# A change to a kernel

A Trainium2 kernel in Tile for eight cores. Each change is traced through the code before it is run; then its result is given, and at the end why.

## The inputs

From the reference program:

~~~python
kernel_name = 'mk_seq_preln_d1_jaxref_r8_f6f91c'
~~~

The reference program's inputs, by name, type and shape, before any split over the cores:

~~~text
L0_attn_x: bfloat16 [16, 256, 128]
L0_attn_Wd_q_w: bfloat16 [128, 64]
L0_attn_Wd_q_b: bfloat16 [64]
L0_attn_Wu_q_w: bfloat16 [64, 128]
L0_attn_Wu_q_b: bfloat16 [128]
L0_attn_Wq_r_w: bfloat16 [64, 128]
L0_attn_Wq_r_b: bfloat16 [128]
L0_attn_Wk_r_w: bfloat16 [128, 128]
L0_attn_Wk_r_b: bfloat16 [128]
L0_attn_Wd_kv_w: bfloat16 [128, 64]
L0_attn_Wd_kv_b: bfloat16 [64]
L0_attn_Wu_k_w: bfloat16 [64, 128]
L0_attn_Wu_k_b: bfloat16 [128]
L0_attn_Wu_v_w: bfloat16 [64, 128]
L0_attn_Wu_v_b: bfloat16 [128]
L0_attn_Wo_w: bfloat16 [128, 128]
L0_attn_Wo_b: bfloat16 [128]
L0_ffn_gate_w: bfloat16 [128, 24]
L0_ffn_gate_b: bfloat16 [24]
L0_ffn_w1: bfloat16 [24, 128, 512]
L0_ffn_b1: bfloat16 [24, 512]
L0_ffn_w2: bfloat16 [24, 512, 128]
L0_ffn_b2: bfloat16 [24, 128]
~~~

## The kernel

This version passes the check below.

~~~python
import numpy as np
import concourse.bass as bass
import concourse.tile as tile
from concourse import mybir
from concourse.replica_groups import get_cc_xor_peer_info
BF = mybir.dt.bfloat16
F32 = mybir.dt.float32
U32 = mybir.dt.uint32
I32 = mybir.dt.int32
F16 = mybir.dt.float16
ACT = mybir.ActivationFunctionType
ALU = mybir.AluOpType
AX = mybir.AxisListType
NE = 24
def input_shard_spec():
    return {"L0_attn_x": (("core_a", "core_b", "hbm"), None, None)}
def _tables():
    import ml_dtypes
    bf = ml_dtypes.bfloat16
    p = np.arange(128)
    ident = np.eye(128, dtype=np.float32)
    bones = (p[:, None] // 8 == p[None, :] // 8).astype(np.float32)
    sel = np.zeros((128, 128), np.float32)
    sel[p % 32 == 0, :] = 1.0
    mask = np.stack([((p // 8) % 4 == j) for j in range(4)], 1).astype(np.float32)
    pos = np.arange(256, dtype=np.float32)[:, None]
    ids = np.arange(64, dtype=np.float32)
    theta = (np.float32(10000.0) ** (-2.0 * ids) / 64).astype(np.float32)
    r = (pos * theta[None]).astype(np.float32)
    order = np.concatenate([np.arange(0, 256, 2), np.arange(1, 256, 2)])
    cos, sin = np.cos(r).T[:, order], np.sin(r).T[:, order]
    cs = np.zeros((128, 2, 256), np.float32)
    cs[0::2, 0] = cos
    cs[1::2, 0] = cos
    cs[0::2, 1] = -sin
    cs[1::2, 1] = sin
    iota = np.tile(np.arange(NE, dtype=np.float32)[None], (128, 1))
    half = np.stack([(p < 64), (p >= 64)], 1).astype(np.float32)
    f32c = np.concatenate([mask, iota, half], 1).astype(np.float32)
    lt = (p[:, None] < p[None, :]).astype(np.float32)
    ones = np.ones((128, 128), np.float32)
    le = np.where(p[:, None] < NE, np.tile(p[:, None].astype(np.float32), (1, 128)), 0.0)
    i64 = np.tile(np.arange(1, 65, dtype=np.float32)[None], (128, 1))
    i64[:, int(CAP):] = -1.0
    i256 = np.tile(np.arange(1, 257, dtype=np.float32)[None], (128, 1))
    i8 = np.tile(np.arange(8, dtype=np.float32)[None], (128, 1))
    rr = np.zeros((128, 4, 12, 4), np.float32)
    rr[:, :, :, 0] = p[:, None, None]
    rr[:, :, :, 1] = 128.0 * np.arange(4)[None, :, None]
    bfa = ident.astype(bf)
    bfc = np.concatenate([bones, lt, ones, le, i64, i256, i8, rr.reshape(128, 192), sel], 1).astype(bf)
    i512 = np.tile(np.arange(512)[None], (128, 1)).astype(np.float16)
    return bfa, bfc, f32c, cs.astype(np.float16), i512
NWARM = 7
SAFE2 = (80.0 * 12.0) ** 2
CAP = 64.0
NV = 6
def moe(nc, tc, cp, wp, d):
    I, lt, ones, le, i64, i256, i8c, half = (d[k] for k in ("I", "lt", "ones", "le", "i64", "i256", "i8c", "half"))
    Rt, cw, M12, Mk, gk, xn2, ident, i512, gates1, b1p, b2p, w1, w2, x1, mine = (d[k] for k in (
        "Rt", "cw", "M12", "Mk", "gk", "xn2", "ident", "i512", "gates1", "b1p", "b2p", "w1", "w2", "x1", "mine"))
    V, T, S, Gp = nc.vector, nc.tensor, nc.scalar, nc.gpsimd
    ENG = mybir.EngineType
    with tc.tile_pool(name="psX", bufs=2, space=bass.MemoryType.PSUM) as psX, \
            tc.tile_pool(name="psH", bufs=3, space=bass.MemoryType.PSUM) as psH, \
            tc.tile_pool(name="psY", bufs=1, space=bass.MemoryType.PSUM) as psY:
        rk1 = cp.tile([128, 4, NE], BF, name="rk1")
        nb = cp.tile([128, 2], F32, name="nb")
        nbm = cp.tile([128, 1 + NE], BF, name="nbm")
        se = cp.tile([128, 2], F32, name="se")
        ntot = cp.tile([128, 1], I32, name="ntot")
        st63 = cp.tile([128, NE], F32, name="st63")
        Eb = cp.tile([128, NV], BF, name="Eb")
        Eb2 = cp.tile([128, NV], BF, name="Eb2")
        eid = cp.tile([1, NV], I32, name="eid")
        v1 = cp.tile([128, 4, NE], F32, name="v1")
        pk = cp.tile([128, 8], F32, name="pk")
        v2 = cp.tile([128, 2, 4, NE], F32, name="v2")
        w1o = cp.tile([128, NV, 512], BF, name="w1o")
        w2o = cp.tile([128, NV, 4, 128], BF, name="w2o")
        Po = cp.tile([128, 8, 256], BF, name="Po")
        Ro = cp.tile([128, 8, 4], BF, name="Ro")
        cwT = cp.tile([128, 4, 128], BF, name="cwT")
        prc = cp.tile([128, 4, NE], F32, name="prc")
        acc = psY.tile([128, 4, 128], F32, tag="acc", name="acc")
        b1v = b1p[:].rearrange("p (f c) -> p c f", c=4)
        w1v = w1[:].rearrange("p e (f c) -> p e c f", c=4)
        w1ov = w1o[:].rearrange("p e (f c) -> p e c f", c=4)
        st = {}
        NC = 7
        R1 = 32 * (NV - 4)
        def build_P(ch):
            Pm = wp.tile([128, 4, 4, 64], BF, tag="Pm", name="Pm", bufs=3)
            st["P", ch] = Pm
            for t in range(4):
                V.tensor_tensor(Pm[:, t], i64[:, None, :].to_broadcast([128, 4, 64]), rk1[:, t, 4 * ch:4 * ch + 4, None].to_broadcast([128, 4, 64]), ALU.is_equal)
        def blocks(k):
            return (64, (2, 2), ident[:, 4 * k:4 * k + 4]) if k < 6 else (32, (4, NV - 4), Eb[:])
        def bias1(k):
            bw, pers, Eh = blocks(k)
            for G in range(2):
                per = pers[G]
                ph = psH.tile([128, per, 4, bw], F32, tag="ph", name="ph")
                st["h", k, G] = ph
                for c in range(4):
                    T.matmul(ph[:, :, c, :], b1v[:, c, :], Eh[:, G * pers[0]:G * pers[0] + per, None].to_broadcast([128, per, bw]), start=(c == 0), stop=True, skip_group_check=True)
        def gather(k):
            px = psX.tile([128, 256], F32, tag="px", name="px")
            st["pi", k] = pi = psY.tile([128, 64], F32, tag="pi", name="pi")
            if k < 6:
                Pf = st["P", k][:].rearrange("p t e r -> p t (e r)")
                for t in range(4):
                    T.matmul(px[:], xn2[:, t, :], Pf[:, t, :], start=(t == 0), stop=(t == 3))
                for G in range(2):
                    for t in range(4):
                        T.matmul(pi[:, 4 * G:4 * G + 4], Pf[:, t, G * 128:(G + 1) * 128], Rt[:, t, 2 * k + G, :], start=(t == 0), stop=(t == 3))
            else:
                for q in range(8):
                    T.matmul(px[:, 0:32 * NV], xn2[:, q % 4, :], Po[:, q, 0:32 * NV], start=(q == 0), stop=(q == 7))
                for G in range(2):
                    for q in range(8):
                        T.matmul(pi[:, 4 * G:4 * G + 3], Po[:, q, G * 128:(G + 1) * 128], Ro[:, q, 0:3], start=(q == 0), stop=(q == 7))
            xg = wp.tile([128, 256], BF, tag="xg", name="xg")
            st["x", k] = xg
            w = 256 if k < 6 else 32 * NV
            S.copy(xg[:, 0:w], px[:, 0:w])
        def info(k):
            pi = st["pi", k]
            n = 4 if k < 6 else 3
            inf = wp.tile([128, 2, 4], F32, tag="inf", name="inf")
            V.tensor_copy(inf[:, :, 0:n], pi[:, 0:8].rearrange("p (g c) -> p g c", g=2)[:, :, 0:n])
            tg = wp.tile([128, 2, 2], F32, tag="tg", name="tg")
            st["tg", k] = tg
            Gp.tensor_tensor(tg[:, 0, :], inf[:, :, 0], inf[:, :, 1], ALU.add)
            if k < 6:
                ga = wp.tile([128, 2, 2], F32, tag="ga", name="ga")
                Gp.tensor_tensor(ga[:], inf[:, :, 2:4], half[:, None, :].to_broadcast([128, 2, 2]), ALU.mult)
                Gp.tensor_tensor(tg[:, 1, :], ga[:, :, 0], ga[:, :, 1], ALU.add)
            else:
                Gp.tensor_copy(tg[:, 1, :], inf[:, :, 2])
        def mm1(k):
            bw, pers, _ = blocks(k)
            for G in range(2):
                ph, per = st["h", k, G], pers[G]
                for i in range(per):
                    for c in range(4):
                        w = w1v[:, 4 * k + G * 2 + i, c, :] if k < 6 else w1ov[:, G * 4 + i, c, :]
                        T.matmul(ph[:, i, c, :], w, st["x", k][:, G * 128 + i * bw:G * 128 + (i + 1) * bw], start=False, stop=True, skip_group_check=True)
                hT = wp.tile([128, per, 4, bw], BF, tag="hT", name="hT", bufs=4)
                S.activation(hT[:], ph[:], ACT.Gelu)
                st["g", k, G] = hT
        def mm2(k):
            bw, pers, _ = blocks(k)
            py = psY.tile([128, 2, 128], F32, tag="py", name="py")
            for G in range(2):
                for c in range(4):
                    for i in range(pers[G]):
                        w = w2[:, 4 * k + G * 2 + i, c, :] if k < 6 else w2o[:, G * 4 + i, c, :]
                        T.matmul(py[i * bw:(i + 1) * bw, G, :], st["g", k, G][:, i, c, :], w, start=(c == 0), stop=(c == 3), tile_position=(0, i * bw), skip_group_check=True)
            yb = wp.tile([128, 2, 128], BF, tag="yb", name="yb")
            st["y", k] = yb
            if k < 6:
                S.copy(yb[:], py[:])
            else:
                S.copy(yb[:, 0], py[:, 0])
                V.tensor_copy(yb[0:R1, 1], py[0:R1, 1])
        def scatter(k):
            tg = st["tg", k]
            for G in range(2):
                C = wp.tile([128, 512], BF, tag="C", name="C", bufs=4)
                V.tensor_scalar(C[:], i512[:], tg[:, 0, G:G + 1], tg[:, 1, G:G + 1], ALU.is_equal, ALU.mult)
                st["C", k, G] = C
        def combine(k):
            for G, t in [(G, t) for G in range(2) for t in range(4)]:
                n = R1 if k == NC - 1 and G else 128
                T.matmul(acc[:, t, :], st["C", k, G][0:n, t * 128:(t + 1) * 128], st["y", k][0:n, G, :], start=False, stop=True, skip_group_check=True)
        with tc.manual_schedule(engines={ENG.PE, ENG.DVE, ENG.Activation, ENG.Pool}):
            bias1(0)
            dummy = cp.tile([128, 1], F32, name="dummy")
            S.activation(dummy[:], M12[:, 3, 0:1], ACT.Gelu)
            prk = psX.tile([128, 4, NE], F32, tag="px", name="prk")
            for t in range(4):
                for u in range(t):
                    T.matmul(prk[:, t, :], ones, M12[:, u, 0:NE], start=(u == 0), stop=False)
                T.matmul(prk[:, t, :], lt, M12[:, t, 0:NE], start=(t == 0), stop=True)
            pcn = psY.tile([128, 64], F32, tag="pi", name="pcn")
            for t in range(4):
                T.matmul(pcn[:, 0:1], M12[:, t, :], ones[:, 0:1], start=(t == 0), stop=(t == 3))
            V.scalar_tensor_tensor(rk1[:], prk[:], 1.0, M12[:, :, 0:NE], ALU.add, ALU.mult)
            S.copy(prc[:], prk[:])
            build_P(0)
            V.tensor_scalar(nb[:, 0:1], pcn[:, 0:1], 1.0 / 32.0, -(CAP - 31.0) / 32.0 - 0.5 + 1.0 / 64.0, ALU.mult, ALU.add)
            gates1()
            V.tensor_scalar(nb[:, 0:1], nb[:, 0:1], 8388608.0, -8388608.0, ALU.add, ALU.add)
            gather(0)
            build_P(1)
            V.tensor_scalar(nb[:, 0:1], nb[:, 0:1], 0.0, None, ALU.max)
            V.tensor_copy(nbm[:, 0:1], nb[:, 0:1])
            V.tensor_scalar(nbm[:, 1:], lt[:, 0:NE], nb[:, 0:1], None, ALU.mult)
            info(0)
            Gp.tensor_copy(Ro[:, :, 0:2], Rt[:, :, 0, 0:2][:, None].to_broadcast([128, 2, 4, 2]))
            Gp.tensor_copy(Ro[:, :, 2], gk[:].rearrange("p k t -> p (k t)"))
            more = None
            for k in range(NC):
                mm1(k)
                if k + 1 < NC:
                    gather(k + 1)
                    if k + 2 < 6:
                        build_P(k + 2)
                    info(k + 1)
                if k == 0:
                    pst = psY.tile([128, 64], F32, tag="py", name="pst")
                    T.matmul(pst[:, 0:1], lt, nbm[:, 0:1], start=True, stop=True)
                    T.matmul(pst[:, 1:1 + NE], ones, nbm[:, 1:], start=True, stop=True)
                    T.matmul(pst[:, 32:33], ones, nbm[:, 0:1], start=True, stop=True)
                    V.tensor_copy(se[:, 0:1], pst[:, 0:1])
                    V.tensor_tensor(se[:, 1:2], pst[:, 0:1], nb[:, 0:1], ALU.add)
                    V.tensor_scalar(ntot[:], pst[:, 32:33], float(-NV), 0.0, ALU.add, ALU.max)
                    V.tensor_scalar(st63[:], pst[:, 1:1 + NE], 32.0, -(CAP - 1.0), ALU.mult, ALU.add)
                    V.tensor_scalar(Eb2[:], i8c[:, 0:NV], se[:, 1:2], None, ALU.is_lt)
                    V.scalar_tensor_tensor(Eb[:], i8c[:, 0:NV], se[:, 0:1], Eb2[:], ALU.is_ge, ALU.mult)
                scatter(k)
                if k == 0:
                    tcw = psX.tile([128, 4, 128], BF, tag="px", name="tcw")
                    for t in range(4):
                        T.transpose(tcw[:, t, :], cw[:, t, :], ident)
                    S.copy(cwT[:], tcw[:])
                    pei = psY.tile([128, 64], F32, tag="py", name="pei")
                    T.matmul(pei[:, 0:NV], le, Eb[:], start=True, stop=True)
                    V.tensor_copy(eid[:], pei[0:1, 0:NV])
                    _, vals = nc.values_load_multi_w_load_instructions(eid[0:1, :], engines=[ENG.SP], min_val=0, max_val=NE - 1,
                                                                       skip_runtime_bounds_check_because="one-hot times iota of 24 is in 0..23")
                    for z in range(NV):
                        nc.sync.dma_start(out=w1o[:, z, :], in_=I["w1"][bass.ds(vals[z], 1)].rearrange("o d f -> d (o f)"))
                        nc.sync.dma_start(out=w2o[:, z], in_=I["w2"][bass.ds(vals[z], 1)].rearrange("o (p c) d -> p (o c) d", c=4))
                    V.tensor_tensor(v1[:], prc[:], st63[:, None, :].to_broadcast([128, 4, NE]), ALU.add)
                    V.scalar_tensor_tensor(v1[:], prc[:], CAP, v1[:], ALU.is_ge, ALU.mult)
                    Gp.tensor_tensor(v2[:], Mk[:], v1[:, None].to_broadcast([128, 2, 4, NE]), ALU.mult)
                if k == 1:
                    V.tensor_reduce(pk[:], v2[:].rearrange("p k t e -> p (k t) e"), AX.X, ALU.add)
                if k in (2, 3):
                    for q in range(4 * k - 8, 4 * k - 4):
                        V.tensor_scalar(Po[:, q, :], i256, pk[:, q:q + 1], None, ALU.is_equal)
                if k:
                    mm2(k - 1)
                if k + 1 < NC:
                    bias1(k + 1)
                if k == 1:
                    for t in range(4):
                        T.matmul(acc[:, t, :], cwT[:, t, :], b2p[:], start=(t == 0), stop=True, skip_group_check=True)
                if k:
                    combine(k - 1)
            mm2(NC - 1)
            combine(NC - 1)
        _, (more,) = nc.values_load_multi_w_load_instructions(ntot[0:1, 0:1], min_val=0, max_val=64, skip_runtime_bounds_check_because="at most 1024 / 32 blocks")
        with tc.If(more > 0, preferred_fallthrough_block=False):
            V.tensor_scalar(pk[:], pk[:], -32.0 * NV, None, ALU.add)
            V.tensor_scalar(se[:], se[:], float(-NV), None, ALU.add)
            with tc.For_i(0, more):
                Pb = wp.tile([128, 8, 32], BF, tag="Pb", name="Pb")
                V.tensor_tensor(Pb[:], i256[:, None, 0:32].to_broadcast([128, 8, 32]), pk[:, :, None].to_broadcast([128, 8, 32]), ALU.is_equal)
                E = wp.tile([128, 3], F32, tag="E", name="E")
                V.tensor_scalar(E[:, 0:1], se[:, 0:1], 0.0, None, ALU.is_le)
                V.tensor_scalar(E[:, 1:2], se[:, 1:2], 0.0, None, ALU.is_gt)
                Eh = wp.tile([128, 1], BF, tag="Eh", name="Eh")
                V.tensor_tensor(Eh[:], E[:, 0:1], E[:, 1:2], ALU.mult)
                pe = psY.tile([128, 64], F32, tag="pi", name="pe")
                T.matmul(pe[:, 0:1], le, Eh[:], start=True, stop=True)
                ei = wp.tile([1, 1], I32, tag="ei", name="ei")
                V.tensor_copy(ei[:], pe[0:1, 0:1])
                _, (ev,) = nc.values_load_multi_w_load_instructions(ei[0:1, 0:1], engines=[mybir.EngineType.SP], min_val=0, max_val=NE - 1,
                                                                    skip_runtime_bounds_check_because="one-hot times iota of 24 is in 0..23")
                wa = wp.tile([128, 512], BF, tag="wa", name="wa", bufs=1)
                wb = wp.tile([128, 4, 128], BF, tag="wb", name="wb", bufs=1)
                nc.sync.dma_start(out=wa[:], in_=I["w1"][bass.ds(ev, 1)].rearrange("o d f -> d (o f)"))
                nc.sync.dma_start(out=wb[:], in_=I["w2"][bass.ds(ev, 1)].rearrange("o (p c) d -> p (o c) d", c=4))
                px = psX.tile([128, 256], F32, tag="px", name="px")
                pi = psY.tile([128, 64], F32, tag="pi", name="pi")
                for q in range(8):
                    T.matmul(px[:, 0:32], xn2[:, q % 4, :], Pb[:, q, :], start=(q == 0), stop=(q == 7))
                for q in range(8):
                    T.matmul(pi[0:32, 0:3], Pb[:, q, :], Ro[:, q, 0:3], start=(q == 0), stop=(q == 7))
                xg = wp.tile([128, 32], BF, tag="xgl", name="xg")
                V.tensor_copy(xg[:], px[:, 0:32])
                inf = wp.tile([32, 4], F32, tag="infl", name="inf")
                V.tensor_copy(inf[:, 0:3], pi[0:32, 0:3])
                V.tensor_tensor(inf[:, 0:1], inf[:, 0:1], inf[:, 1:2], ALU.add)
                ph = psH.tile([128, 4, 32], F32, tag="ph", name="ph")
                for c in range(4):
                    T.matmul(ph[:, c, :], b1p[:].rearrange("p (f c) -> p c f", c=4)[:, c, :], Eh[:].to_broadcast([128, 32]), start=(c == 0), stop=True, skip_group_check=True)
                for c in range(4):
                    T.matmul(ph[:, c, :], wa[:].rearrange("p (f c) -> p c f", c=4)[:, c, :], xg[:], start=False, stop=True, skip_group_check=True)
                hT = wp.tile([128, 4, 32], BF, tag="hTl", name="hT")
                S.activation(hT[:], ph[:], ACT.Gelu)
                py = psY.tile([128, 128], F32, tag="py", name="py")
                for c in range(4):
                    T.matmul(py[0:32, :], hT[:, c, :], wb[:, c, :], start=(c == 0), stop=(c == 3))
                yb = wp.tile([32, 128], BF, tag="ybl", name="yb")
                S.copy(yb[:], py[0:32, :])
                C = wp.tile([32, 512], BF, tag="Cl", name="C")
                V.tensor_scalar(C[:], i512[0:32, :], inf[:, 0:1], inf[:, 2:3], ALU.is_equal, ALU.mult)
                po = psX.tile([128, 4, 128], F32, tag="px", name="po")
                for t in range(4):
                    T.matmul(po[:, t, :], C[:, t * 128:(t + 1) * 128], yb[:], start=(t == 0), stop=True, skip_group_check=True)
                V.tensor_tensor(x1[:], x1[:], po[:], ALU.add)
                V.tensor_scalar(pk[:], pk[:], -32.0, None, ALU.add)
                V.tensor_scalar(se[:], se[:], -1.0, None, ALU.add)
        for b in range(2):
            V.tensor_tensor(mine[b].rearrange("p (t d) -> p t d", t=2), x1[:, 2 * b:2 * b + 2], acc[:, 2 * b:2 * b + 2], ALU.add)
def kernel(tc, ins, outs):
    nc = tc.nc
    I = {k.replace("L0_attn_", "").replace("L0_ffn_", ""): v for k, v in ins.items()}
    bfa_np, bfc_np, f32c_np, cs_np, i512_np = _tables()
    bfa_d = nc.inline_tensor(bfa_np, name="bfa")
    bfc_d = nc.inline_tensor(bfc_np, name="bfc")
    f32c_d = nc.inline_tensor(f32c_np, name="f32c")
    cs_d = nc.inline_tensor(cs_np, name="cs")
    i512_d = nc.inline_tensor(i512_np, name="i512")
    V, T, S, G = nc.vector, nc.tensor, nc.scalar, nc.gpsimd
    from contextlib import ExitStack
    with ExitStack() as st:
        cp = st.enter_context(tc.tile_pool(name="const", bufs=1))
        wp = st.enter_context(tc.tile_pool(name="work", bufs=2))
        def row(v):
            return v.rearrange("(o d) -> o d", o=1)
        WP = cp.tile([128, 4, 128], BF, name="WP")
        WC = cp.tile([128, 3, 128], BF, name="WC")
        BR = cp.tile([128, 4, 128], BF, name="BR")
        wd = cp.tile([128, 128], BF, name="wd")
        BG = cp.tile([128, 128 + NE], BF, name="BG")
        b1p = cp.tile([128, 512], BF, name="b1p")
        b2p = cp.tile([128, 128], BF, name="b2p")
        nh = cp.tile([128, 4], F32, name="nh")
        M12 = cp.tile([128, 4, 128], BF, name="M12")
        cw = cp.tile([128, 4, 128], BF, name="cw")
        vaug = cp.tile([128, 4, 16, 9], BF, name="vaug")
        V.memset(BR[:], 0.0)
        V.memset(WP[:, 2:4, :], 0.0)
        V.memset(nh[:, 0:2], -0.5)
        V.memset(nh[:, 2:4], float(np.e))
        V.memset(WP[64:128, 0, :], 0.0)
        V.memset(WC[:], 0.0)
        V.memset(M12[:], 0.0)
        for t_ in (BG, b1p, b2p):
            V.memset(t_[:], 0.0)
        V.memset(vaug[:], 1.0)
        x_sb = cp.tile([128, 2, 2, 128], BF, name="x_sb")
        ident_t = cp.tile([128, 128], BF, name="ident_sb")
        cs = cp.tile([128, 2, 256], F16, name="cs_sb")
        f32c = cp.tile([128, 6 + NE], F32, name="f32c_sb")
        bfc = cp.tile([128, bfc_np.shape[1]], BF, name="bfc_sb")
        wo = cp.tile([128, 128], BF, name="wo")
        gw = cp.tile([128, NE], BF, name="gw")
        i512 = cp.tile([128, 512], F16, name="i512_sb")
        w1 = cp.tile([128, NE, 512], BF, name="w1")
        w2 = cp.tile([128, NE, 4, 128], BF, name="w2")
        SP = nc.sync
        def brow(q, out, n):
            q.dma_start(out=out, in_=row(I[n]))
        SP.dma_start(out=x_sb[:, 0], in_=I["x"][0].rearrange("(p q) d -> p q d", q=2))
        S.dma_start(out=ident_t[:], in_=bfa_d[:, :])
        S.dma_start(out=x_sb[:, 1], in_=I["x"][1].rearrange("(p q) d -> p q d", q=2))
        SP.dma_start(out=wd[:, 0:64], in_=I["Wd_q_w"][:, :])
        S.dma_start(out=wd[:, 64:128], in_=I["Wd_kv_w"][:, :])
        brow(G, WP[0:1, 3, :], "Wk_r_b")
        brow(G, WP[0:1, 2, :], "Wq_r_b")
        brow(G, BR[0:1, 1, :], "Wu_q_b")
        SP.dma_start(out=WP[:, 1, :], in_=I["Wk_r_w"][:, :])
        S.dma_start(out=WP[0:64, 0, :], in_=I["Wq_r_w"][:, :])
        brow(SP, BR[0:1, 0, 0:64], "Wd_q_b")
        brow(S, BR[0:1, 0, 64:128], "Wd_kv_b")
        SP.dma_start(out=cs[:], in_=cs_d[:, :, :])
        S.dma_start(out=WC[0:64, 0, :], in_=I["Wu_q_w"][:, :])
        SP.dma_start(out=WC[64:128, 1, :], in_=I["Wu_k_w"][:, :])
        SP.dma_start(out=f32c[:], in_=f32c_d[:, :])
        SP.dma_start(out=WC[64:128, 2, :], in_=I["Wu_v_w"][:, :])
        SP.dma_start(out=bfc[:], in_=bfc_d[:, :])
        SP.dma_start(out=wo[:], in_=I["Wo_w"][:, :])
        SP.dma_start(out=gw[:], in_=I["gate_w"][:, :])
        SP.dma_start(out=b1p[0:NE, :], in_=I["b1"][:, :])
        SP.dma_start(out=b2p[0:NE, :], in_=I["b2"][:, :])
        SP.dma_start(out=i512[:], in_=i512_d[:, :])
        for q in range(6):
            e0 = q * 4
            SP.dma_start(out=w1[:, e0:e0 + 4, :], in_=I["w1"][e0:e0 + 4].rearrange("e d f -> d e f"))
            SP.dma_start(out=w2[:, e0:e0 + 4], in_=I["w2"][e0:e0 + 4].rearrange("e (p c) d -> p e c d", c=4))
        ident = ident_t[:]
        bones, lt, ones, le, i64, i256, i8c = (bfc[:, x:y] for x, y in ((0, 128), (128, 256), (256, 384), (384, 512), (512, 576), (576, 832), (832, 840)))
        rr = bfc[:, 840:1032].rearrange("p (t g c) -> p t g c", t=4, g=12)
        sel = bfc[:, 1032:1160]
        mask = f32c[:, 0:4]
        iota = f32c[:, 4:4 + NE]
        half = f32c[:, 4 + NE:6 + NE]
        Rt = cp.tile([128, 4, 12, 4], BF, name="Rt")
        Mk = cp.tile([128, 2, 4, NE], BF, name="Mk")
        gk = cp.tile([128, 2, 4], BF, name="gk")
        xn2 = cp.tile([128, 4, 128], BF, name="xn2")
        x1 = cp.tile([128, 4, 128], F32, name="x1")
        wsw = cp.tile([128, 4, 128], BF, name="wsw")
        bc = cp.tile([128, 9], F32, name="bc")
        x1T = cp.tile([128, 2, 2, 128], BF, name="x1T")
        gwc = cp.tile([128, 3, NE], F32, name="gwc")
        gwh = cp.tile([128, 2, NE], BF, name="gwh")
        negm = cp.tile([128, 2], F32, name="negm")
        s2 = WP[:].rearrange("p w (i two) -> p w i two", two=2)
        d2 = wsw[:].rearrange("p w (i two) -> p w i two", two=2)
        QT = cp.tile([128, 2, 256], BF, name="QT")
        KT = cp.tile([128, 2, 256], BF, name="KT")
        QM = cp.tile([128, 2, 4, 256], BF, name="QM")
        xn = cp.tile([128, 2, 2, 128], BF, name="xn")
        xnT = cp.tile([128, 2, 256], BF, name="xnT")
        ctT = cp.tile([128, 2, 256], BF, name="ctT")
        t12 = cp.tile([128, 2, 2, 2, 256], BF, name="t12")
        at = cp.tile([128, 2, 2, 4, 4, 8], BF, name="at")
        bnd = cp.tile([128, 2], F32, name="bnd")
        mv = cp.tile([128, 2, 2, 2], F32, name="mv")
        ve = cp.tile([128, 2, 2], F32, name="ve")
        vaug5 = vaug[:].rearrange("p t (g j) c -> p t g j c", j=4)
        D = bass.ds
        def ln_bn(src):
            bs = [wp.tile([128, 6], F32, tag="bs", name="bs", bufs=4) for t in range(2)]
            for t in range(2):
                V.bn_stats(bs[t][:], src(t))
            return bs
        def ln_agg(bs, w):
            for t in range(2):
                V.bn_aggr(mv[:, w, t, :], bs[t][:])
            V.tensor_scalar(ve[:, w, :], mv[:, w, :, 1], 1e-5, None, ALU.add)
        def ln_rs(w, act=False):
            rs = wp.tile([128, 2], F32, tag="rs", name="rs", bufs=4)
            if act:
                S.activation(rs[:], ve[:, w, :], ACT.Ln)
                S.activation(rs[:], rs[:], ACT.Exp, scale=-0.5)
            else:
                G.tensor_tensor(rs[:], ve[:, w, :], nh[:, 0:2], ALU.pow)
            return rs
        def ln_out(src, dst, w, rs):
            for t in range(2):
                V.tensor_scalar(dst(t), src(t), mv[:, w, t, 0:1], rs[:, t:t + 1], ALU.subtract, ALU.mult)
        ENG = mybir.EngineType
        with tc.tile_pool(name="psM", bufs=1, space=bass.MemoryType.PSUM) as psM, \
                tc.tile_pool(name="psO", bufs=1, space=bass.MemoryType.PSUM) as psO, \
                tc.tile_pool(name="psT", bufs=3, space=bass.MemoryType.PSUM) as psT:
            def m_tile(shape, dt, name):
                return psM.tile(shape, dt, tag="m", name=name)
            def acc_mm(out, l, r, start=False):
                T.matmul(out, l, r, start=start, stop=True, skip_group_check=True)
            def evac(b, out, in_, c):
                if b == 0:
                    S.activation(out, in_, ACT.Identity, bias=bc[:, c:c + 1])
                else:
                    V.tensor_scalar(out, in_, bc[:, c:c + 1], None, ALU.add)
            fr = {}
            def F_tp(b, cpy):
                tp = psO.tile([128, 2, 128], BF, tag="po", name="tp")
                for t in range(2):
                    T.transpose(tp[:, t, :], xn[:, b, t, :], ident)
                cpy(xnT[:, b], tp[:].rearrange("p a b -> p (a b)"))
            def F_ct(b, pct):
                acc_mm(pct, wd[:], xnT[:, b], start=True)
                evac(0, ctT[:, b], pct, 0)
            def rope(b, w, pr):
                for s in range(2):
                    V.scalar_tensor_tensor(t12[:, b, w, s, :], pr[:, s, :], bc[:, 1 + 2 * w + s:2 + 2 * w + s], cs[:, s, :], ALU.add, ALU.mult)
            def F_rk(b, prk):
                acc_mm(prk[:, 0, :], WP[:, 1, :], xnT[:, b], start=True)
                acc_mm(prk[:, 1, :], wsw[:, 1, :], xnT[:, b])
                rope(b, 1, prk)
            def F_rq(b, prq):
                acc_mm(prq[:, 0, :], WP[:, 0, :], ctT[:, b], start=True)
                acc_mm(prq[:, 1, :], wsw[:, 0, :], ctT[:, b])
                rope(b, 0, prq)
            def F_pk(b, pk, pq):
                acc_mm(pk, WC[:, 1, :], ctT[:, b], start=True)
                acc_mm(pq, WC[:, 0, :], ctT[:, b], start=(b == 0))
            def F_pi(b, pk):
                for s in range(2):
                    acc_mm(pk, ident, t12[:, b, 1, s, :])
                if b == 0:
                    evac(b, KT[:, b], pk, 6)
            def F_pq(b, pk, pq):
                for s in range(2):
                    acc_mm(pq, ident, t12[:, b, 0, s, :])
                if b == 0:
                    V.tensor_scalar(QM[:, b, 0, :], pq, bc[:, 5:6], mask[:, 0:1], ALU.add, ALU.mult)
                else:
                    evac(b, KT[:, b], pk, 6)
                evac(b, QT[:, b], pq, 5)
                for j in range(1 if b == 0 else 0, 4):
                    V.tensor_scalar(QM[:, b, j, :], QT[:, b], mask[:, j:j + 1], None, ALU.mult)
            def F_v(b):
                pv = m_tile([128, 2, 128], F32, "pv")
                for t in range(2):
                    acc_mm(pv[:, t, :], ctT[:, b, t * 128:(t + 1) * 128], WC[:, 2, :], start=(t == 0))
                V.tensor_copy(vaug[:, 2 * b:2 * b + 2, :, 0:8], pv[:].rearrange("p t (h d) -> p t h d", d=8))
            sqs = {}
            def squares(b):
                sqs[b] = sq = wp.tile([128, 2, 256], BF, tag="sq", name="sq")
                G.tensor_tensor(sq[:, 0, :], QT[:, b], QT[:, b], ALU.mult)
                G.tensor_tensor(sq[:, 1, :], KT[:, b], KT[:, b], ALU.mult)
            def bound(b):
                sq = sqs[b]
                pb = m_tile([128, 2, 256], F32, "pb")
                acc_mm(pb[:].rearrange("p a b -> p (a b)"), bones, sq[:].rearrange("p a b -> p (a b)"), start=True)
                mm = wp.tile([128, 2], F32, tag="mm", name="mm")
                V.tensor_reduce(mm[:], pb[:], AX.X, ALU.max)
                V.tensor_tensor(bnd[:, b:b + 1], mm[:, 0:1], mm[:, 1:2], ALU.mult)
            def st_mms(kt, qm, psts, nm=None):
                if nm is not None:
                    for g in range(4):
                        r = slice(32 * g, 32 * g + 32)
                        T.matmul(psts[g // 2][:, g % 2, :, :], sel[r, :], nm[r, None, :].to_broadcast([32, 2, 256]), start=True, stop=True, tile_position=(32 * g, 0))
                for kc in range(2):
                    for g in range(4):
                        r = slice(32 * g, 32 * g + 32)
                        T.matmul(psts[g // 2][:, g % 2, kc, :], kt[r, kc * 128:(kc + 1) * 128], qm[r, :], start=(nm is None and kc == 0), stop=True,
                                 tile_position=(32 * g, 0), skip_group_check=True)
            def st_tiles():
                return [psT.tile([128, 2, 2, 256], F32, tag="st", name="pst") for _ in range(2)]
            def exp_of(pst):
                pT = wp.tile([128, 2, 2, 256], BF, tag="pT", name="pT", bufs=6)
                S.activation(pT[:], pst[:], ACT.Exp, scale=1.0 / 12.0)
                return pT
            def pv_mms(pT, outs_, vs):
                for gi in range(2):
                    for qt in range(2):
                        for kc in range(2):
                            T.matmul(outs_(gi, qt), pT[:, gi, kc, qt * 128:(qt + 1) * 128], vs(gi, kc), start=(kc == 0), stop=(kc == 1))
            def norm(b, po):
                rec = wp.tile([128, 2, 16], F32, tag="rec", name="rec")
                V.reciprocal(rec[:], po[:, :, :, 8])
                V.tensor_tensor(at[:, b].rearrange("p q g j c -> p q (g j) c"), po[:, :, :, 0:8], rec[:, :, :, None].to_broadcast([128, 2, 16, 8]), ALU.mult)
            def T_o(b):
                ta = m_tile([128, 2, 128], BF, "ta")
                for qt in range(2):
                    T.transpose(ta[:, qt, :], at[:, D(b, 1), qt].rearrange("p o g j c -> p (o g j c)"), ident)
                aT = wp.tile([128, 2, 128], BF, tag="aT", name="aT")
                V.tensor_scalar(aT[:], ta[:], bc[:, 7:8], None, ALU.add)
                return aT
            def T_b(b, pw):
                for qt in range(2):
                    acc_mm(pw[:, qt, :], ident[:, 0:1].to_broadcast([128, 128]), BG[:, 0:128], start=(qt == 0))
                    acc_mm(pw[:, qt, :], ident, x_sb[:, D(b, 1), qt].rearrange("p o d -> p (o d)"))
            def T_bT(b, pwT, start):
                for qt in range(2):
                    acc_mm(pwT[:, qt, :], x_sb[:, D(b, 1), qt].rearrange("p o d -> p (o d)"), ident, start=(start and qt == 0))
            def T_w(b, aT, pw, pwT):
                for qt in range(2):
                    acc_mm(pw[:, qt, :], aT[:, qt, :], wo[:])
                acc_mm(pwT.rearrange("p a b -> p (a b)"), wo[:], aT[:].rearrange("p a b -> p (a b)"))
            def T_s(b, pw, pwT, act):
                bs = ln_bn(lambda t: pw[:, t, :])
                oT = x1T[:, D(b, 1)].rearrange("p o t d -> p (o t) d")
                if act:
                    S.activation(oT, pwT, ACT.Identity, bias=bc[:, 8:9])
                    S.copy(x1[:, D(2 * b, 2), :], pw)
                    ln_agg(bs, 1)
                    V.tensor_scalar(negm[:], mv[:, 1, :, 0], -1.0, None, ALU.mult)
                else:
                    ln_agg(bs, 1)
                    V.tensor_scalar(oT, pwT, bc[:, 8:9], None, ALU.add)
                    V.tensor_copy(x1[:, D(2 * b, 2), :], pw)
            def T_x(b, rs):
                ln_out(lambda t: x1[:, D(2 * b + t, 1), :].rearrange("p o d -> p (o d)"), lambda t: xn2[:, D(2 * b + t, 1), :].rearrange("p o d -> p (o d)"), 1, rs)
            def T_p(b):
                pg = m_tile([128, 2, NE], F32, "pg")
                for t in range(2):
                    for w in range(2):
                        acc_mm(pg[:, t, :], x1T[:, D(b, 1), t, :].rearrange("p o d -> p (o d)"), gwh[:, w, :], start=(t == 0 and w == 0))
                return pg
            def T_g(b, pg, rs, act):
                sl = D(2 * b, 2)
                lg = wp.tile([128, 2, NE], F32, tag="lg", name="lg")
                for t in range(2):
                    V.scalar_tensor_tensor(lg[:, t, :], pg[:, t, :], rs[:, t:t + 1], gwc[:, 2, :], ALU.mult, ALU.add)
                m8 = wp.tile([128, 2, 8], F32, tag="m8", name="m8")
                i8 = wp.tile([128, 2, 8], U32, tag="i8", name="i8")
                for t in range(2):
                    V.max(m8[:, t, :], lg[:, t, :])
                for t in range(2):
                    V.max_index(i8[:, t, :], m8[:, t, :], lg[:, t, :])
                dd = wp.tile([128, 2], F32, tag="dd", name="dd")
                V.tensor_tensor(dd[:], m8[:, :, 1], m8[:, :, 0], ALU.subtract)
                e2 = wp.tile([128, 2], F32, tag="e2", name="e2")
                if act:
                    S.activation(e2[:], dd[:], ACT.Exp)
                else:
                    G.tensor_tensor(e2[:], nh[:, 2:4], dd[:], ALU.pow)
                for k in range(2):
                    V.tensor_tensor(Mk[:, k, sl, :], iota[:, None, :].to_broadcast([128, 2, NE]), i8[:, :, k, None].to_broadcast([128, 2, NE]), ALU.is_equal)
                V.tensor_tensor(M12[:, sl, 0:NE], Mk[:, 0, sl, :], Mk[:, 1, sl, :], ALU.add)
                e2s[0] = e2
            e2s = {}
            def T_q(b):
                sl = D(2 * b, 2)
                e2 = e2s[0]
                gt = wp.tile([128, 2, 2], F32, tag="gt", name="gt")
                V.tensor_scalar(gt[:, 0, :], e2[:], 1.0, None, ALU.add)
                V.reciprocal(gt[:, 0, :], gt[:, 0, :])
                V.tensor_tensor(gt[:, 1, :], gt[:, 0, :], e2[:], ALU.mult)
                V.tensor_copy(gk[:, :, sl], gt[:])
            def T_c(b):
                sl = D(2 * b, 2)
                cw2 = wp.tile([128, 2, 2, NE], BF, tag="cw2", name="cw2")
                V.tensor_tensor(cw2[:], Mk[:, :, sl, :], gk[:, :, sl, None].to_broadcast([128, 2, 2, NE]), ALU.mult)
                V.tensor_tensor(cw[:, sl, 0:NE], cw2[:, 0], cw2[:, 1], ALU.add)
                V.tensor_copy(Rt[:, sl, :, 2:4], cw[:, sl, 0:NE].rearrange("p t (g c) -> p t g c", c=2))
            with tc.manual_schedule(engines={ENG.PE, ENG.DVE, ENG.Activation, ENG.Pool}):
                S.preload_act_table_set("natural_log_exp_and_others")
                stA, stB, stC = (psT.tile([128, 2, 2, 256], F32, tag="st", name="pr") for _ in range(3))
                pct = psO.tile([128, 256], F32, tag="po", name="pct")
                for _ in range(NWARM):
                    acc_mm(stB[:, 0].rearrange("p a b -> p (a b)"), M12[:, 0, :], M12[:].rearrange("p a b -> p (a b)"), start=True)
                def x_of(b):
                    return lambda t: x_sb[:, b, t, :]
                ln_agg(ln_bn(x_of(0)), 0)
                ln_out(x_of(0), lambda t: xn[:, 0, t, :], 0, ln_rs(0))
                brow(G, BR[0:1, 2, :], "Wu_k_b")
                for w in range(2):
                    V.tensor_copy(d2[:, :, :, w], s2[:, :, :, 1 - w])
                F_tp(0, V.tensor_copy)
                bs1 = ln_bn(x_of(1))
                pb_ = stC[:, 1, 0, :]
                cols = ((BR, 0), (WP, 2), (wsw, 2), (WP, 3), (wsw, 3), (BR, 1), (BR, 2), (BR, 3), (BG, 0))
                def col_mm(out, c):
                    src = cols[c][0][:, cols[c][1], :] if c < 8 else BG[:, 0:128]
                    acc_mm(out, src, ident[:, 0:1], start=True)
                for c in range(5):
                    col_mm(pb_[:, c:c + 1], c)
                V.tensor_copy(bc[:, 0:5], pb_[:, 0:5])
                pct = m_tile([128, 256], F32, "pct")
                F_ct(0, pct[:])
                F_rk(0, stA[:, 0])
                ln_agg(bs1, 0)
                rs1 = ln_rs(0)
                F_rq(0, stB[:, 0])
                ln_out(x_of(1), lambda t: xn[:, 1, t, :], 0, rs1)
                pb2 = stA[:, 1, 0, :]
                for c in (5, 6):
                    col_mm(pb2[:, c:c + 1], c)
                V.tensor_copy(bc[:, 5:7], pb2[:, 5:7])
                pq0 = m_tile([128, 256], F32, "pq0")
                F_pk(0, stC[:, 0, 0, :], pq0[:])
                F_pi(0, stC[:, 0, 0, :])
                F_pq(0, stC[:, 0, 0, :], pq0[:])
                F_tp(1, S.copy)
                F_ct(1, stC[:, 1, 1, :])
                brow(G, BR[0:1, 3, :], "Wu_v_b")
                brow(G, BG[0:1, 0:128], "Wo_b")
                brow(G, BG[0:1, 128:128 + NE], "gate_b")
                squares(0)
                G.tensor_copy(Rt[:], rr)
                G.memset(cw[:], 0.0)
                tiles, pTs, pos = {}, {}, {}
                def scores(p):
                    tiles[p] = st_tiles()
                    st_mms(KT[:, p // 4], QM[:, p // 4, p % 4], tiles[p])
                def pvs(p, gp):
                    b, j = p // 4, p % 4
                    if j == 0 and gp == 0:
                        pos[b] = psO.tile([128, 2, 16, 9], F32, tag="po", name="po")
                    pv_mms(pTs[p, gp], lambda gi, qt: pos[b][:, qt, 4 * (2 * gp + gi) + j, :], lambda gi, kc: vaug[:, 2 * b + kc, 4 * (2 * gp + gi) + j, :])
                scores(0)
                F_v(0)
                hold = {}
                def misc_tile():
                    hold["m"] = m_tile([128, 2, 256], F32, "pf")
                    return hold["m"]
                def verdict():
                    over = wp.tile([128, 2], BF, tag="over", name="over")
                    V.tensor_scalar(over[:], bnd[:], SAFE2, None, ALU.is_lt)
                    pf = m_tile([128, 2], F32, "pf")
                    acc_mm(pf[:], ones, over[:], start=True)
                    fs = wp.tile([1, 1], F32, tag="fs", name="fs")
                    V.tensor_reduce(fs[:], pf[0:1, :], AX.X, ALU.add)
                    V.tensor_scalar(flag[:], fs[:], -1.0, 256.0, ALU.mult, ALU.add)
                def late_consts():
                    pbv = m_tile([128, 128], F32, "pbv")
                    for c in (7, 8):
                        col_mm(pbv[:, c:c + 1], c)
                    acc_mm(pbv[:, 32:32 + NE], ones, gw[:], start=True)
                    acc_mm(pbv[:, 64:64 + NE], ident[:, 0:1].to_broadcast([128, 128]), BG[:, 128:128 + NE], start=True)
                    V.tensor_copy(bc[:, 7:9], pbv[:, 7:9])
                    V.tensor_copy(gwc[:, 2, :], pbv[:, 64:64 + NE])
                    V.scalar_tensor_tensor(gwc[:, 0, :], pbv[:, 32:32 + NE], -1.0 / 128.0, gw[:], ALU.mult, ALU.add)
                    G.tensor_copy(gwh[:, 0, :], gwc[:, 0, :])
                    G.tensor_tensor(gwh[:, 1, :], gwc[:, 0, :], gwh[:, 0, :], ALU.subtract)
                flag = cp.tile([1, 1], I32, name="flag")
                def pkq(f):
                    f(1, hold["m"][:, 1], hold["m"][:, 0])
                def rkq():
                    F_rk(1, psO.tile([128, 2, 256], F32, tag="po", name="prk1")[:])
                    F_rq(1, misc_tile()[:])
                def tail0(step):
                    pw = hold["pw"] if "pw" in hold else None
                    if step == 0:
                        hold["aT0"] = T_o(0)
                    elif step == 1:
                        hold["pw"] = m_tile([128, 4, 128], F32, "pw")
                        T_b(0, hold["pw"][:, 0:2])
                    elif step == 2:
                        T_bT(0, pw[:, 2:4], False)
                        T_w(0, hold["aT0"], pw[:, 0:2], pw[:, 2:4])
                        T_s(0, pw[:, 0:2], pw[:, 2:4], False)
                        hold["rs0"] = ln_rs(1)
                        T_x(0, hold["rs0"])
                def pre1():
                    hold["pw1"] = pw1 = psT.tile([128, 2, 4, 128], F32, tag="st", name="pw1")
                    T_b(1, pw1[:, 0, 0:2])
                    T_bT(1, pw1[:, 1, 0:2], True)
                fill = {(0, -1): rkq, (1, 0): lambda: (misc_tile(), pkq(F_pk)), (1, 1): lambda: (F_pi(1, hold["m"][:, 1]), pkq(F_pq), squares(1)),
                        (2, 1): lambda: F_v(1), (3, 0): lambda: bound(0), (3, 1): late_consts, (4, 1): lambda: bound(1), (5, 0): lambda: tail0(0), (5, 1): lambda: tail0(1),
                        (6, 0): lambda: tail0(2), (6, 1): lambda: T_g(0, T_p(0), hold["rs0"], False), (7, 0): pre1, (7, 1): verdict}
                for p in range(8):
                    pTs[p, 0] = exp_of(tiles[p][0])
                    if (p, -1) in fill:
                        fill[p, -1]()
                    if p < 7:
                        scores(p + 1)
                    if (p, 0) in fill:
                        fill[p, 0]()
                    if p > 4:
                        pvs(p - 1, 0)
                    if p:
                        pvs(p - 1, 1)
                    if p == 4:
                        norm(0, pos[0])
                    if p < 4 or p == 7:
                        pvs(p, 0)
                    pTs[p, 1] = exp_of(tiles[p][1])
                    if (p, 1) in fill:
                        fill[p, 1]()
                pvs(7, 1)
                norm(1, pos[1])
                aT = T_o(1)
                T_q(0)
                pw1 = hold["pw1"]
                T_w(1, aT, pw1[:, 0, 0:2], pw1[:, 1, 0:2])
                T_s(1, pw1[:, 0, 0:2], pw1[:, 1, 0:2], True)
            _, (unsafe,) = nc.values_load_multi_w_load_instructions(flag[0:1, 0:1], min_val=0, max_val=256, skip_runtime_bounds_check_because="a count of at most 256")
            with tc.If(unsafe > 0, preferred_fallthrough_block=False):
                with tc.For_i(0, 2) as b:
                    with tc.For_i(0, 4) as j:
                        qs = wp.tile([128, 256], BF, tag="qs", name="qs")
                        V.tensor_copy(qs[:], QM[:, D(b, 1), D(j, 1), :].rearrange("p a b c -> p (a b c)"))
                        ks = wp.tile([128, 256], BF, tag="ks", name="ks")
                        V.tensor_copy(ks[:], KT[:, D(b, 1), :].rearrange("p a c -> p (a c)"))
                        vs = wp.tile([128, 2, 4, 9], BF, tag="vs", name="vs")
                        V.tensor_copy(vs[:], vaug5[:, D(2 * b, 2), :, D(j, 1), :].rearrange("p t g o c -> p t g (o c)"))
                        mw = wp.tile([128, 2, 128], BF, tag="mw", name="mw")
                        V.memset(mw[:], 0.0)
                        for gp in range(2):
                            ps = psT.tile([128, 2, 2, 256], F32, tag="st", name="ps")
                            for qt in range(2):
                                for gi in range(2):
                                    g = 2 * gp + gi
                                    r = slice(32 * g, 32 * g + 32)
                                    T.matmul(ps[:, gi, qt, :], qs[r, qt * 128:(qt + 1) * 128], ks[r, :], start=True, stop=True, tile_position=(32 * g, 0))
                            V.tensor_reduce(mw[:].rearrange("p q (g c) -> p g q c", g=4)[:, 2 * gp:2 * gp + 2, :, 0], ps[:], AX.X, ALU.max, negate=True)
                        tm = m_tile([128, 2, 128], BF, "tm")
                        for qt in range(2):
                            T.transpose(tm[:, qt, :], mw[:, qt, :], ident)
                        nm = wp.tile([128, 256], BF, tag="nm", name="nm")
                        V.tensor_copy(nm[:], tm[:].rearrange("p a b -> p (a b)"))
                        psts = st_tiles()
                        st_mms(ks, qs, psts, nm)
                        po = psO.tile([128, 2, 4, 9], F32, tag="po", name="po")
                        for gp in range(2):
                            pv_mms(exp_of(psts[gp]), lambda gi, qt: po[:, qt, 2 * gp + gi, :], lambda gi, kc: vs[:, kc, 2 * gp + gi, :])
                        rec = wp.tile([128, 2, 4], F32, tag="recx", name="rec")
                        V.reciprocal(rec[:], po[:, :, :, 8])
                        V.tensor_tensor(at[:, D(b, 1), :, :, D(j, 1), :].rearrange("p o q g j c -> p (o q) g (j c)"), po[:, :, :, 0:8],
                                        rec[:, :, :, None].to_broadcast([128, 2, 4, 8]), ALU.mult)
                    aT = T_o(b)
                    pw = m_tile([128, 4, 128], F32, "pw")
                    T_b(b, pw[:, 0:2])
                    T_bT(b, pw[:, 2:4], False)
                    T_w(b, aT, pw[:, 0:2], pw[:, 2:4])
                    T_s(b, pw[:, 0:2], pw[:, 2:4], False)
                    V.tensor_scalar(negm[:], mv[:, 1, :, 0], -1.0, None, ALU.mult)
                    rs = ln_rs(1)
                    T_x(b, rs)
                    T_g(b, T_p(b), rs, False)
                    T_q(b)
                    T_c(b)
            with tc.manual_schedule(engines={ENG.PE, ENG.DVE, ENG.Activation, ENG.Pool}):
                rs = ln_rs(1, True)
                nmr = wp.tile([128, 2], F32, tag="nmr", name="nmr")
                G.tensor_tensor(nmr[:], negm[:], rs[:], ALU.mult)
                T_g(1, T_p(1), rs, True)
                for t in range(2):
                    S.activation(xn2[:, 2 + t, :], x1[:, 2 + t, :], ACT.Identity, bias=nmr[:, t:t + 1], scale=rs[:, t:t + 1])
                T_q(1)
                T_c(0)
        every = [cp.tile([128, 8, 256], BF, name="every%d" % b) for b in range(2)]
        for ev in every:
            G.memset(ev[:], 0.0)
        mine = [ev[:, 0, :] for ev in every]
        def gates1():
            sl = slice(2, 4)
            cw2 = wp.tile([128, 2, 2, NE], BF, tag="cw2", name="cw2")
            V.tensor_tensor(cw2[:], Mk[:, :, sl, :], gk[:, :, sl, None].to_broadcast([128, 2, 2, NE]), ALU.mult)
            V.tensor_tensor(cw[:, sl, 0:NE], cw2[:, 0], cw2[:, 1], ALU.add)
            V.tensor_copy(Rt[:, sl, :, 2:4], cw[:, sl, 0:NE].rearrange("p t (g c) -> p t g c", c=2))
        moe(nc, tc, cp, wp, dict(I=I, cw=cw, lt=lt, ones=ones, le=le, i64=i64, i256=i256, i8c=i8c, half=half, Rt=Rt, M12=M12, Mk=Mk, gk=gk, xn2=xn2,
                                 ident=ident, i512=i512, gates1=gates1, b1p=b1p, b2p=b2p, w1=w1, w2=w2, x1=x1, mine=mine))
        with tc.collective(replica_groups=[list(range(8))], shared_outs=[ev[:] for ev in every], sems=2) as cc:
            for arm in tc.SwitchCoreId([ENG.Pool]):
                rank = arm.logical % 8
                root = arm.logical - rank
                if rank:
                    to = get_cc_xor_peer_info(arm.logical, rank, node_id_4=arm.node_id_4)
                    for b in range(2):
                        cc.remote_dma(every[b][:, rank, :], mine[b], remote_sem=cc.sems[b], pid=to.peer_pid, routing_id=to.peer_routing_id, dma_engine_mask=to.peer_dma_mask)
                else:
                    cc.wait_entry_barrier(synchronizes=[ev[:] for ev in every])
                    n = sum(bin(get_cc_xor_peer_info(root + r, r, node_id_4=arm.node_id_4).peer_dma_mask).count("1") for r in range(1, 8))
                    for b in range(2):
                        cc.wait_inc(cc.sems[b], n, acquire=[every[b][:]])
        oT = outs[0][:, :, :].rearrange("(r b) (p q) d -> p b r (q d)", q=2, b=2)
        for q in range(4):
            (nc.sync, nc.scalar)[q % 2].dma_start(out=oT[:, q // 2, 4 * (q % 2):4 * (q % 2) + 4], in_=every[q // 2][:, 4 * (q % 2):4 * (q % 2) + 4, :])
~~~

## The check

Each version is built for the chip and then run in the instruction-level simulator with its race detector on. The run must end, and the outputs must be finite and agree with the reference within bounds. A version can fail by a data race, a semaphore race, a deadlock, NaN or inf, wrong values, a read of memory that it has not written, or a refusal by the build. The simulator fills memory that was never written with NaN and refuses most reads of bytes that still belong to an earlier tile. Tile gives a tile its slot at its first write; tiles of one tag take their slots in the order in which the code first writes them, while other ready work may be reordered; a deadlock over slots is found when the kernel is built.

## Change 1, to the kernel above

~~~diff
--- before.py
+++ after.py
@@ -306,7 +306,7 @@
                 V.tensor_scalar(pk[:], pk[:], -32.0, None, ALU.add)
                 V.tensor_scalar(se[:], se[:], -1.0, None, ALU.add)
         for b in range(2):
-            V.tensor_tensor(mine[b].rearrange("p (t d) -> p t d", t=2), x1[:, 2 * b:2 * b + 2], acc[:, 2 * b:2 * b + 2], ALU.add)
+            V.tensor_tensor(mine[b][:].rearrange("p o (t d) -> p (o t) d", t=2), x1[:, 2 * b:2 * b + 2], acc[:, 2 * b:2 * b + 2], ALU.add)
 def kernel(tc, ins, outs):
     nc = tc.nc
     I = {k.replace("L0_attn_", "").replace("L0_ffn_", ""): v for k, v in ins.items()}
@@ -792,10 +792,8 @@
                     S.activation(xn2[:, 2 + t, :], x1[:, 2 + t, :], ACT.Identity, bias=nmr[:, t:t + 1], scale=rs[:, t:t + 1])
                 T_q(1)
                 T_c(0)
-        every = [cp.tile([128, 8, 256], BF, name="every%d" % b) for b in range(2)]
-        for ev in every:
-            G.memset(ev[:], 0.0)
-        mine = [ev[:, 0, :] for ev in every]
+        every = [cp.tile([128, 7, 256], BF, name="every%d" % b) for b in range(2)]
+        mine = [cp.tile([128, 1, 256], BF, name="mine%d" % b) for b in range(2)]
         def gates1():
             sl = slice(2, 4)
             cw2 = wp.tile([128, 2, 2, NE], BF, tag="cw2", name="cw2")
@@ -811,12 +809,15 @@
                 if rank:
                     to = get_cc_xor_peer_info(arm.logical, rank, node_id_4=arm.node_id_4)
                     for b in range(2):
-                        cc.remote_dma(every[b][:, rank, :], mine[b], remote_sem=cc.sems[b], pid=to.peer_pid, routing_id=to.peer_routing_id, dma_engine_mask=to.peer_dma_mask)
+                        cc.remote_dma(every[b][:, rank - 1, :], mine[b][:, 0, :], remote_sem=cc.sems[b], pid=to.peer_pid, routing_id=to.peer_routing_id, dma_engine_mask=to.peer_dma_mask)
                 else:
                     cc.wait_entry_barrier(synchronizes=[ev[:] for ev in every])
                     n = sum(bin(get_cc_xor_peer_info(root + r, r, node_id_4=arm.node_id_4).peer_dma_mask).count("1") for r in range(1, 8))
                     for b in range(2):
                         cc.wait_inc(cc.sems[b], n, acquire=[every[b][:]])
         oT = outs[0][:, :, :].rearrange("(r b) (p q) d -> p b r (q d)", q=2, b=2)
+        for b in range(2):
+            (nc.sync, nc.scalar)[b].dma_start(out=oT[:, b, 0:1], in_=mine[b][:])
         for q in range(4):
-            (nc.sync, nc.scalar)[q % 2].dma_start(out=oT[:, q // 2, 4 * (q % 2):4 * (q % 2) + 4], in_=every[q // 2][:, 4 * (q % 2):4 * (q % 2) + 4, :])
+            k0, k1 = ((0, 4), (4, 7))[q % 2]
+            (nc.sync, nc.scalar)[q % 2].dma_start(out=oT[:, q // 2, 1 + k0:1 + k1], in_=every[q // 2][:, k0:k1, :])
~~~

### Trace

1. The hunks in order.
 - End of `moe`: `mine[b]` becomes a tile of shape [128, 1, 256], viewed with `"p o (t d) -> p (o t) d"`.
 - Allocation in `kernel`: `every` shrinks from [128, 8, 256] to [128, 7, 256], the loop `G.memset(ev[:], 0.0)` goes, and `mine` becomes two tiles `mine0` and `mine1` in `cp`.
 - Remote DMA: the destination index goes from `rank` to `rank - 1`, and the source is `mine[b][:, 0, :]`. Semaphores `cc.sems[b]` and count `n` are untouched.
 - Output: two new DMAs store `mine[b]` to `oT[:, b, 0:1]`. The four old ones now store slots 0:4 and 4:7 of `every` to output rows 1:5 and 5:8.

2. Is the new add legal, and do the shapes agree? `mine[b][:]` is [128, 1, 256]. With t=2 and d=128, the view is [128, 2, 128]. `x1[:, 2 * b:2 * b + 2]` and `acc[:, 2 * b:2 * b + 2]` are both [128, 2, 128]. Exactly one input, `acc`, lies in PSUM, which is within the one-PSUM-input limit for VectorE in the Trainium skill's page "PSUM — Partial Sum Buffer". The output is bf16 in SBUF. Each `mine` tile is written whole, 256 elements per partition, before anything reads it. This closes.

3. Does space change? Before, two tiles of 8·256·2 = 4096 bytes made 8192 bytes per partition. After, two of 7·512 = 3584 bytes and two of 512 bytes make 8192. No growth. The names `mine0`, `mine1`, `every0` and `every1` are distinct tags in a pool with `bufs=1`, so none waits for another's slot.

4. Do the remote indices stay in range and distinct? Rank 1 writes slot 0, rank 4 writes slot 3, rank 7 writes slot 6, the last of seven. Source and destination are both [128, 256]. The sum in `n` still runs over r = 1..7, one DMA per peer per b, so the number of increments on each `cc.sems[b]` is unchanged. The semaphore side closes.

5. Do the output DMAs cover the right rows? `oT` is [p, b, r, 256] with r = 0..7. The new DMAs fill r = 0 from `mine[b]`. For q = 0, k0:k1 = 0:4 goes to rows 1:5, that is ranks 1 to 4. For q = 1, 4:7 goes to rows 5:8, ranks 5 to 7. For q = 2 and 3 the same happens with b = 1. Rows 0, 1..4 and 5..7 are disjoint and complete. On the root, values land where the earlier mapping put them.

6. Does anything race on `mine`? Its writer is the VectorE add. The readers are the Pool arm's `cc.remote_dma` and the SP/ACT store. Two reads do not conflict, and Tile derives the waits behind the add from the tile's accesses. Nothing writes `mine` afterwards. On the root, the stores of `every` follow `cc.wait_inc(cc.sems[b], n, acquire=[every[b][:]])`, which names the whole tile. This holds.

7. What did the removed memset provide? It ran on every core, outside any switch, and wrote all eight slots of both tiles. The add then overwrote slot 0. Remaining writers of `every` after the change: only `cc.remote_dma(every[b][:, rank - 1, :], ...)`. Its target is set by `to = get_cc_xor_peer_info(arm.logical, rank, ...)`. With `root = arm.logical - rank`, logical cores 0..7 have rank equal to their index, and index xor rank is 0. All seven peers therefore write core 0's SBUF. None writes a local copy, and nobody writes the copy held by cores 1 to 7.

8. Who reads `every` on cores 1 to 7? The final loop `for q in range(4)` stands after the collective block and outside `tc.SwitchCoreId`, so each core runs it. Take core 3: its arm sends `mine[0]` and `mine[1]` to core 0, then the loop DMAs its own `every0[:, 0:4, :]`, `every0[:, 4:7, :]` and the same for `every1`. Before, those bytes were zeros from the memset. Now no instruction on core 3 or any peer has written them. Is there another write that could fill them? `shared_outs`, `wait_entry_barrier` and `wait_inc` are declarations and waits, and the last two run only in the rank-0 arm. None writes data on core 3.

9. Could the read be harmless because those outputs are not compared? In the passing code, cores 1 to 7 stored zeros in seven of eight row groups, so their outputs evidently were not held to the full reference. That removes a value mismatch as the symptom, but not the read itself. The check fails a version for reading memory that it has not written, and unwritten memory is filled with NaN. Whether the checker looks at such a core's store is not shown. The printed lines leave the read plain.

10. Weighing. Shapes, indices, counts, space and ordering all close, and the root's result is right. The one fault is certain on every schedule: on seven cores, the four stores read 7·256 elements per partition of each `every` tile that no one wrote, once the memset is gone. The forecast is a read of never-written memory. Some chance of passing remains if non-root stores are ignored, and the same NaN could instead be reported as non-finite output.

Verdict before the run: it reads memory that it has not written, or goes out of bounds (chance of passing: 30 in 100).

### Result

The version read memory that it had not written, or went out of bounds.

~~~text
concourse.bass_interp.WorkerFailure: Worker process crashed during simulation: 3 (exit code 1), 5 (exit code 1)
Worker 3 raised RuntimeError: Attempt to read data for sbuf tensor every0_875 (id: 121) accessed memory that's uninitialized
(The other workers' errors are in this exception's `raised`, and on stderr.)
~~~

## Trying a fix

Step 8 found it: the message's workers 3 and 5 are non-root cores, and `every0_875` is their local `every0`, read by the final stores. The deleted `G.memset(ev[:], 0.0)` is the fault. Restoring it on both seven-slot tiles initializes every read and keeps separate `mine`.

~~~diff
--- before.py
+++ after.py
@@ -794,4 +794,6 @@
                 T_c(0)
         every = [cp.tile([128, 7, 256], BF, name="every%d" % b) for b in range(2)]
+        for ev in every:
+            G.memset(ev[:], 0.0)
         mine = [cp.tile([128, 1, 256], BF, name="mine%d" % b) for b in range(2)]
         def gates1():
~~~

The memset writes all 7·256 elements of both tiles on every core, so stores on cores 1 to 7 again read zeros. On core 0 the tiles stay in `shared_outs`, which orders the memset before peers' writes as in the passing kernel. Space stays 8192 bytes per partition and the counts stay unchanged. The remaining risk is ordering around the separate `mine` tiles, which the first error may have hidden; it looks small. Chance of passing: 90 in 100.

The patched version passed the check.

The run confirms that the restored memset closes the read and that ordering around the separate `mine` tiles passes the race detector; the version was not run on a chip. The patch cures the fault. It gives up the part of the change that dropped the memset, also on core 0, where peers overwrite all seven slots. The smaller `every` and the separate `mine` stay.

## Why change 1 failed

The rule that decides is the check's: no read of memory that was never written. It applies to each core's own SBUF, so a peer's write to core 0 initialises nothing on the sender. Before the change, the memset outside the switch gave every core its own zeros, and these protected the output loop.

On a chip (not run) the same stores would copy leftover SBUF bytes to the outputs of cores 1 to 7. Core 0's result comes from seven received slots and `mine`. In the passing version those other outputs hold zeros outside row 0, so likely only the checker objects.

The trace in hindsight. Steps 7 and 8 decided it. The sums of steps 3 to 5 hold when recounted: 8·256·2 = 4096 bytes against 3584 + 512; slots 0 to 6; rows 0, 1 to 4, 5 to 7. Step 9's inference that the other cores' outputs are not held to the full reference rested on the passing kernel, not on a printed checker line. The result settles its doubt about reporting: the simulator refuses the read itself, before any output comparison, so ignored stores would not have saved the version.

To carry over. When a change removes an initialising memset from a tile that only remote writes fill, check each core's own copy: a core that only sends still needs a local write to the bytes before any of the code that it runs reads them, inside the switch or after it.
